# A change to a kernel

A Trainium2 kernel in Tile. Each change is traced through the code before it is run; then its result is given, and at the end why.

## The inputs

From the reference program:

~~~python
kernel_name = 'mk_adj_preln_d2_adj_512_cc55c8'
def setup_inputs(seed: int = 0):
    np.random.seed(seed)
    _w = jnp.asarray
    def _rec_inputs():
        import jax
        import jax.numpy as jnp
        _gk = jax.random.key(seed)
        x = -0.001547 + 1.001 * jax.random.normal(jax.random.fold_in(_gk, 1), (128, 128, 512), jnp.float32)
        _w = (1.0 + jnp.arange(128, dtype=jnp.float32)) ** -0.5
        _w = _w / _w.mean()
        _pij = jnp.clip(0.03125 * _w[:, None] * _w[None, :], 0.0, 1.0)
        _a = jax.random.uniform(jax.random.fold_in(_gk, 2), (128, 128)) < _pij
        _a = jnp.logical_or(_a, jnp.swapaxes(_a, -1, -2))
        _a = jnp.logical_or(_a, jnp.eye(128, dtype=bool))
        _af = _a.astype(jnp.float32)
        _af = _af * jax.random.uniform(jax.random.fold_in(_gk, 3), (128, 128), jnp.float32, 0.05, 0.237401)
        adj = _af
        return x, adj
    x, adj = _rec_inputs()
    def _L0_gnn_setup():
        import jax, jax.numpy as jnp
        import numpy as np
        key = jax.random.key(seed)
        k1, k2, k3, k4 = jax.random.split(key, 4)
        B, D, N = (4, 128, 512)
        scale = 1.0 / np.sqrt(2 * D)
        x = jax.random.normal(k1, (B, D, N), dtype=jnp.float32)
        W1 = jax.random.normal(k2, (D, D), dtype=jnp.float32) * scale
        W2 = jax.random.normal(k3, (D, D), dtype=jnp.float32) * scale
        b = jax.random.normal(k4, (D,), dtype=jnp.float32) * scale
        return {'x': x, 'W1': W1, 'W2': W2, 'b': b}
    _L0_gnn_all = _L0_gnn_setup()
    _L0_gnn_in = {k: v for k, v in _L0_gnn_all.items() if k in ('b', )}
    del _L0_gnn_all
    def _L1_gnn_setup():
        import jax, jax.numpy as jnp
        import numpy as np
        B, N, D = (4, 2048, 512)
        H, HD = (8, 64)
        key = jax.random.key(seed)
        ks = jax.random.split(key, 6)
        x = jax.random.normal(ks[0], (B, N, D), dtype=jnp.float32)
        adj = (jax.random.uniform(ks[1], (N, N)) < 0.1).astype(jnp.float32)
        adj = jnp.maximum(adj, jnp.eye(N, dtype=jnp.float32))
        s = 0.02
        Wq = jax.random.normal(ks[2], (D, H * HD), dtype=jnp.float32) * s
        Wk = jax.random.normal(ks[3], (D, H * HD), dtype=jnp.float32) * s
        Wv = jax.random.normal(ks[4], (D, H * HD), dtype=jnp.float32) * s
        bq = jnp.zeros((H * HD,), dtype=jnp.float32)
        bk = jnp.zeros((H * HD,), dtype=jnp.float32)
        bv = jnp.zeros((H * HD,), dtype=jnp.float32)
        return {'x': x, 'adj': adj, 'Wq': Wq, 'bq': bq, 'Wk': Wk, 'bk': bk, 'Wv': Wv, 'bv': bv}
    _L1_gnn_all = _L1_gnn_setup()
    _L1_gnn_in = {k: v for k, v in _L1_gnn_all.items() if k in ('Wq', 'bq', 'Wk', 'bk', 'Wv', 'bv', )}
    del _L1_gnn_all
    return {
        "x": x,
        "adj": adj,
        "L0_gnn_b": _L0_gnn_in["b"],
        "L1_gnn_Wq": _L1_gnn_in["Wq"],
        "L1_gnn_bq": _L1_gnn_in["bq"],
        "L1_gnn_Wk": _L1_gnn_in["Wk"],
        "L1_gnn_bk": _L1_gnn_in["bk"],
        "L1_gnn_Wv": _L1_gnn_in["Wv"],
        "L1_gnn_bv": _L1_gnn_in["bv"],
    }
~~~

## The kernel

This version passes the check below. Parts that the changes do not touch are left out, as marked.

~~~python
from contextlib import ExitStack
import concourse.bass as bass
import concourse.tile as tile
from concourse import mybir
from concourse.masks import make_identity
from concourse._compat import with_exitstack
F32 = mybir.dt.float32
I32 = mybir.dt.int32
AF = mybir.ActivationFunctionType
ALU = mybir.AluOpType
AX = mybir.AxisListType
PSUM = bass.MemoryType.PSUM
P = 128
G = 4
H, HD = 8, 64
HE = HD + 1
# ... lines 17 to 21 left out
def general(ctx, tc, x, b0_sb, bq_sb, bk_sb, bv_sb, w, W, adj_sb, adjT, ident, mhalf, out):
    nc = tc.nc
    for name in "qkv":
        nc.sync.dma_start(W[name], w[name].rearrange("(c p) f -> p c f", p=P))
    B, D, N = x.shape
    sb = ctx.enter_context(tc.tile_pool(name="gen", bufs=1))
    ps = ctx.enter_context(tc.tile_pool(name="gen_ps", bufs=1, space=PSUM))
    mask = sb.tile([P, D], F32, name="g_mask")
    nc.vector.tensor_scalar(mask, adj_sb, 0.0, -1e9, op0=ALU.is_equal, op1=ALU.mult)
    mask_h = mask.unsqueeze(1).to_broadcast([P, H, D])
    with tc.For_i(0, B) as b:
        xt = sb.tile([P, N], F32, name="g_x")
# ... lines 34 to 42 left out
        hn = sb.tile([P, N], F32, name="g_hn")
        nc.vector.tensor_scalar(hn, xt, mv[:, 0:1], 0.0, op0=ALU.subtract, op1=ALU.max)
        nc.scalar.activation(hn, hn, AF.Copy, scale=rstd)
        ph = ps.tile([P, NC, D], F32, name="g_ph")
        for c in range(NC):
            nc.tensor.transpose(ph[:, c, :], hn[:, c * P : (c + 1) * P], ident)
        hT = sb.tile([P, NC, D], F32, name="g_hT")
        nc.scalar.copy(hT, ph)
        pa = ps.tile([P, N], F32, name="g_pa")
# ... lines 52 to 55 left out
        nc.vector.tensor_scalar(c_sb, amax, b0_sb, 0.0, op0=ALU.add, op1=ALU.max)
        qkT = []
        for name, bias, scale in (("q", bq_sb, HD ** -0.5), ("k", bk_sb, 1.0)):
            t = sb.tile([P, NC, D], F32, name=f"g_{name}T")
            for f in range(NC):
                pp = ps.tile([P, D], F32, name="g_pp")
# ... lines 62 to 66 left out
                nc.vector.tensor_scalar(
                    t[:, f, :], pp, bias[:, f : f + 1], scale, op0=ALU.add, op1=ALU.mult
                )
            qkT.append(t)
        pv = ps.tile([P, N], F32, name="g_pa")
# ... lines 72 to 75 left out
        v = sb.tile([P, N], F32, name="g_v")
        nc.vector.tensor_add(v, pv, bv_sb)
        psc = ps.tile([P, 2, NC, D], F32, name="g_psc")
        for f in range(NC):
            for j in range(2):
                r = slice(j * HD, (j + 1) * HD)
# ... lines 82 to 84 left out
        w = sb.tile([P, H, D], F32, name="g_w")
        nc.vector.tensor_tensor(
            w, psc.rearrange("p j f d -> p (j f) d"), mask_h, op=ALU.add
# ... lines 88 to 91 left out
        for h in range(H):
            nc.scalar.activation(
                w[:, h, :], w[:, h, :], AF.Exp, bias=nmax[:, h : h + 1],
# ... lines 95 to 98 left out
        wT = sb.tile([P, H, D], F32, name="g_wT")
        for half in range(2):
            pw = ps.tile([P, NC, D], F32, name="g_ph")
# ... lines 102 to 104 left out
        pav = ps.tile([P, NC, 2, HD], F32, name="g_pav")
        for j in range(2):
            for f in range(NC):
                h = 2 * f + j
                nc.tensor.matmul(
                    pav[:, f, j, :], wT[:, j * NC + f, :], v[:, h * HD : (h + 1) * HD],
                    start=True, stop=True,
                )
        o = sb.tile([P, NC, 2, HD], F32, name="g_o")
        nc.vector.tensor_tensor(
            o, pav,
            rs.rearrange("p j f -> p f j").unsqueeze(3).to_broadcast([P, NC, 2, HD]),
            op=ALU.mult,
        )
        y = sb.tile([P, N], F32, name="g_y")
        nc.vector.scalar_tensor_tensor(
            y, xt, c_sb, o.rearrange("p f j d -> p (f j d)"), op0=ALU.add, op1=ALU.add
        )
        nc.sync.dma_start(out[bass.ds(b, 1)].rearrange("b p n -> p (b n)"), y)
@with_exitstack
def tile_adj_preln_d2(
    ctx: ExitStack,
    tc: tile.TileContext,
    x: bass.AP,
    adj: bass.AP,
    b0: bass.AP,
    wq: bass.AP,
    bq: bass.AP,
    wk: bass.AP,
    bk: bass.AP,
    wv: bass.AP,
    bv: bass.AP,
    out: bass.AP,
):
    nc = tc.nc
    B, D, N = x.shape
    NG = B // G
    T = G * D
    HT2 = T // 2
    const = ctx.enter_context(tc.tile_pool(name="const", bufs=1))
# ... lines 145 to 151 stand in the diff
    bv_sb = const.tile([P, N], F32, name="bv_sb")
    ident = const.tile([P, P], F32, name="ident")
    mhalf = const.tile([P, 1], F32, name="mhalf")
    adjT = const.tile([P, D], F32, name="adjT")
    live = const.tile([P, D], F32, name="live")
    RS = const.tile([P, B, H], F32, name="RS")
# ... lines 158 to 169 stand in the diff
        X, HN, TB, HT, HB, H2, QT, KT, C, AMAX, WA, RSTD, NMR, PR = ({} for _ in range(14))
        def bank(k):
            return ps.tile([P, 512], F32, name=f"bk{k}")
        def x_of(b):
            return X[b // 2][:, b % 2, :]
        def load(p):
            X[p] = xpool.tile([P, 2, N], F32, name="xp")
            nc.sync.dma_start(X[p], x[2 * p : 2 * p + 2].rearrange("b p n -> p b n"))
        def load_w(eng, name, h):
            src = dict(q=wq, k=wk, v=wv)[name]
            eng.dma_start(
                W[name][:, 2 * h : 2 * h + 2, :],
                src[2 * h * P : (2 * h + 2) * P].rearrange("(c p) f -> p c f", p=P),
            )
        nc.vector.memset(mhalf, -0.5)
        nc.scalar.dma_start(adj_sb, adj)
        for p in range(2):
            X[p] = xpool.tile([P, 2, N], F32, name="xp")
        for i in range(G):
            nc.sync.dma_start(x_of(i), x[i])
        nc.scalar.activation(live[:, 0:1], mhalf, AF.Copy)
        for name in "qkv":
            for h in range(2):
                load_w(nc.sync, name, h)
        nc.gpsimd.dma_start(b0_sb, b0.rearrange("(p o) -> p o", o=1))
        nc.gpsimd.dma_start(bq_sb, bq.rearrange("(c p) -> p c", p=P), allow_slow_non_contiguous=True)
        nc.gpsimd.dma_start(bk_sb, bk.rearrange("(c p) -> p c", p=P), allow_slow_non_contiguous=True)
        nc.gpsimd.dma_start(bv_sb, bv.rearrange("(o f) -> o f", o=1).to_broadcast([P, N]))
        for p in range(2, 5):
# ... lines 199 to 201 left out
        nc.gpsimd.memset(V[:, :, :, HD:HE], 1.0)
        pt = bank(0)
        nc.tensor.transpose(pt[:, :D], adj_sb, ident)
        nc.scalar.copy(adjT, pt[:, :D])
        live_h = live.unsqueeze(1).to_broadcast([P, NC, D])
        def norm(m):
            g, i = divmod(m, G)
            if i == 0:
                HT[g] = proj.tile([P, G, NC, D], F32, name="hT")
                AMAX[g] = stat.tile([P, G], F32, name="amax")
                C[g] = stat.tile([P, G], F32, name="c")
            if m < G:
                if m == 0:
                    O[0] = one.tile([P, G, N], F32, name="o")
                HN[m] = O[0][:, m]
            else:
                HN[m] = work.tile([P, N], F32, name="hn", bufs=3)
# ... lines 219 to 228 left out
        def norm_act(m):
            HN[m] = work.tile([P, N], F32, name="hn", bufs=3)
            neg = stat.tile([P, 1], F32, name="neg", bufs=2)
            sq = stat.tile([P, 1], F32, name="sq", bufs=2)
            nc.scalar.activation(HN[m], x_of(m), AF.Copy, scale=-1.0 / N, accum_out=neg)
            nc.scalar.activation(HN[m], x_of(m), AF.Square, bias=neg, accum_out=sq)
            ve = stat.tile([P, 1], F32, name="ve")
            nc.gpsimd.tensor_scalar(ve, sq, 1.0 / N, EPS, op0=ALU.mult, op1=ALU.add)
# ... lines 237 to 240 left out
        def norm_end(m, bv=True):
            nc.scalar.activation(HN[m], x_of(m), AF.Relu, scale=RSTD[m], bias=NMR[m])
            if m >= G and bv:
                add_bv(m)
        def add_bv(m):
            x_m = x_of(m)
            nc.gpsimd.tensor_tensor(x_m, x_m, bv_sb, op=ALU.add)
        def blocks(m):
            g, i = divmod(m, G)
# ... lines 250 to 254 left out
        def move(m):
            g, i = divmod(m, G)
# ... lines 257 to 263 left out
        def transposes(m):
            g, i = divmod(m, G)
            ph = bank(3 + i % 2).rearrange("p (c d) -> p c d", c=NC)
            for c in range(NC):
                nc.tensor.transpose(ph[:, c], HN[m][:, c * P : (c + 1) * P], ident)
            nc.scalar.copy(HT[g][:, i], ph)
        def adjacency(m):
            g, i = divmod(m, G)
            pa = bank(7 if g > 0 else 5 + i % 2)
            nc.tensor.matmul(pa, adjT, HN[m], start=True, stop=True)
            nc.vector.reduce_max(AMAX[g][:, i : i + 1], pa, axis=AX.X)
            if i == G - 1:
                nc.vector.tensor_scalar(C[g], AMAX[g], b0_sb, 0.0, op0=ALU.add, op1=ALU.max)
        def h_quarters(g):
            if g in HB:
                return
            t = HT[g]
            t1 = t[:, 2:4, 0:2]
            if g == 0:
                t1 = one.tile([P, 4, D], F32, name="h23").rearrange("p (t c) d -> p t c d", t=2)
            HB[g] = dict(
                t1=t1,
                b11=t[:, 0:2, 0:2], b12=t[:, 2:4, 0:2], b21=t[:, 0:2, 2:4], b22=t[:, 2:4, 2:4]
            )
        def h_sum(g, k):
            o, a, b = ("t3 b22 b12", "t1 b12 b11", "t2 b22 t1", "t4 b21 t2")[k].split()
            h_quarters(g)
            if o != "t1":
                HB[g][o] = one.tile([P, 2, 2, D], F32, name=f"hs{k}")
# ... lines 293 to 300 stand in the diff
                (t[:, 3], b[:, 1, 0], t[:, 2]),
            ):
                nc.gpsimd.tensor_tensor(o, x, y, op=ALU.subtract)
# ... lines 304 to 314 stand in the diff
                    (s[2], s[0], ALU.subtract, a[:, 0, 0]),
                    (s[1], a[:, 0, 0], ALU.subtract, a[:, 1, 0]),
                    (s[3], a[:, 0, 1], ALU.subtract, s[2]),
                ):
                    eng.tensor_tensor(o, x, y, op=op)
        def weight_sum(eng, n, k):
            if k == 0:
                w = W[n]
                WA[n] = dict(
                    a11=w[:, 0:2, 0:HT2], a21=w[:, 0:2, HT2:N],
                    a12=w[:, 2:4, 0:HT2], a22=w[:, 2:4, HT2:N],
                    **{f"s{j + 1}": WS[n][:, j] for j in range(4)},
                )
            o, a, op, b = ("s1 a21 + a22", "s2 s1 - a11", "s3 a11 - a21", "s4 a12 - s2")[k].split()
            eng.tensor_tensor(
                WA[n][o], WA[n][a], WA[n][b], op=ALU.add if op == "+" else ALU.subtract
            )
        def weight_sums(eng, n):
            for k in range(4):
                weight_sum(eng, n, k)
# ... lines 335 to 346 stand in the diff
                o = (QT if self.n == "q" else KT)[self.g]
# ... lines 348 to 368 stand in the diff
                if self.n == "v":
                    nc.scalar.copy(out, self.view(bank))
                    return
                bias = bq_sb if self.n == "q" else bk_sb
                for r in range(2):
                    nc.scalar.activation(
# ... lines 375 to 525 stand in the diff
            h = HT[0][:, 2 * t : 2 * t + 2]
            pq = bank(2 * t + f).rearrange("p (r n) -> p r n", r=2)
            for r in range(2):
                for c in range(NC):
                    nc.tensor.matmul(
                        pq[:, r, :], W["q"][:, c, (2 * f + r) * P : (2 * f + r + 1) * P],
                        h[:, :, c], start=r == 0 and c == 0, stop=r == 1 and c == NC - 1,
                        skip_group_check=True,
                    )
            for r in range(2):
                k = 2 * f + r
                nc.scalar.activation(
                    QT[0][:, k, t * HT2 : (t + 1) * HT2], pq[:, r], AF.Identity,
                    bias=bq_sb[:, k : k + 1],
                )
        def spare_tile():
            t = proj.tile([P, NQ, 2, NC, Q], F32, name="tb")
            return t.rearrange("p a i c r -> p (a i c r)")
        def scores(g):
            for i in range(G):
                psc = [bank(2 * i + j).rearrange("p (f d) -> p f d", f=NC) for j in range(2)]
                for f in range(NC):
                    for j in range(2):
                        r = slice(j * HD, (j + 1) * HD)
                        nc.tensor.matmul(
                            psc[j][:, f, :],
                            KT[g][r, f, i * D : (i + 1) * D],
                            QT[g][r, f, i * D : (i + 1) * D],
                            start=True, stop=True,
                        )
                w = w_of[g * G + i] = work.tile([P, 2, NC, D], F32, name="w")
                for j in range(2):
                    nc.scalar.activation(w[:, j], psc[j], AF.Exp, scale=HD ** -0.5)
        def mask(eng, b, j):
            w = w_of[b]
            eng.tensor_tensor(w[:, j], w[:, j], live_h, op=ALU.mult)
        def apply(g, n_last=G):
            o = O[g] = one.tile([P, G, N], F32, name="o")
            parts = []
            for i in range(G):
                b = g * G + i
                w = w_of.pop(b)
                if i % n_last == 0:
                    last = bank(7 if i == 0 else 0)
                main = bank(3 + i)
                for h in range(H):
                    pav, c = (main, h * HE) if h < H - 1 else (last, i % n_last * HE)
                    for k in range(2):
                        r = slice(k * HD, (k + 1) * HD)
# ... lines 575 to 578 left out
                parts.append((
                    main[:, 0 : 7 * HE].rearrange("p (h e) -> p h e", e=HE),
                    RS[:, b, 0:7],
                    o[:, i, 0 : 7 * HD].rearrange("p (h d) -> p h d", d=HD),
                ))
                if i % n_last == n_last - 1:
                    i0 = i + 1 - n_last
                    parts.append((
                        last[:, 0 : n_last * HE].rearrange("p (i e) -> p i e", e=HE),
                        RS[:, b + 1 - n_last : b + 1, 7],
                        o[:, i0 : i + 1, 7 * HD : N],
                    ))
            for po, rs, oo in parts:
                nc.vector.reciprocal(rs, po[:, :, HD])
                nc.vector.tensor_tensor(
                    oo, po[:, :, 0:HD],
                    rs.unsqueeze(2).to_broadcast([P, rs.shape[1], HD]), op=ALU.mult,
                )
        def add_c(b):
            x_b = x_of(b)
            nc.scalar.activation(x_b, x_b, AF.Identity, bias=C[b // G][:, b % G : b % G + 1])
        def residual(b, eng=nc.vector):
            y = O[b // G][:, b % G]
            eng.tensor_tensor(y, x_of(b), y, op=ALU.add)
            nc.sync.dma_start(out[b], y)
        def count(b0, b1):
            r = RS[:, b0:b1].rearrange("p b h -> p (b h)")
            ok = (spare_tile() if b0 == 0 else live)[:, 0 : (b1 - b0) * H]
            cnt = const.tile([P, 1], F32, name=f"cnt{len(CNT)}")
            CNT.append(cnt)
            nc.vector.tensor_single_scalar(ok, r, SUM_LO, op=ALU.is_ge)
            nc.vector.scalar_tensor_tensor(
                ok, r, SUM_HI, ok, op0=ALU.is_le, op1=ALU.mult, accum_out=cnt
# ... lines 612 to 622 stand in the diff
                norm(m)
                if m < 2:
                    norm_end(m)
            transposes(0)
            transposes(1)
            norm_end(2)
            norm_end(3)
            nc.vector.tensor_single_scalar(live, adjT, 0.0, op=ALU.not_equal)
            adjacency(0)
            adjacency(1)
            transposes(2)
            transposes(3)
            weight_sums(nc.gpsimd, "v")
            plain_q(0, 0)
            weight_sums(nc.vector, "k")
            for k in range(4):
                h_sum(0, k)
            adjacency(2)
            norm(G)
            norm_end(G)
            plain_q(0, 1)
            norm(G + 1)
            norm_end(G + 1)
            adjacency(3)
            plain_q(1, 0)
            blocks(G)
            blocks(G + 1)
            move(G + 1)
            plain_q(1, 1)
            k = Products(0, "k")
            more = {
                0: [(adjacency, G), (norm, G + 2), (norm_end, G + 2)],
                1: [(norm, G + 3), (norm_end, G + 3), (blocks, G + 2)],
                2: [(adjacency, G + 1)], 3: [(blocks, G + 3), (move, G + 3)],
                4: [(adjacency, G + 2)], 5: [(adjacency, G + 3)],
            }
            for s, p in enumerate((k.p1, k.p6, k.p2, k.p7, k.p5, k.p4, k.p3)):
                p()
                for f, m in more.get(s, ()):
                    f(m)
            weight_sums(nc.gpsimd, "q")
            weight_blocks(nc.gpsimd, "q")
            for g in range(NG):
                b = g * G
# ... lines 667 to 687 stand in the diff
                m = b + 2 * G
                if g + 1 < NG:
                    if g > 0:
                        blocks(m - 2)
                        blocks(m - 1)
                        move(m - 1)
                        for i in range(G):
                            residual(b - G + i, nc.gpsimd)
                    if m < B:
                        norm(m)
                        norm(m + 1)
                    else:
# ... lines 700 to 717 stand in the diff
                    if g + 3 < NG:
                        add(8, load, 2 * g + 6)
                else:
                    for k, s in enumerate((0, 0, 0, 0, 2, 2, 3, 4)):
                        add(s, mask, nc.vector, b + k // 2, k % 2)
                    for i, s in enumerate((0, 0, 0, 1)):
                        add(s, residual, b - G + i)
# ... lines 725 to 734 stand in the diff
                    for p in ps_:
                        p()
                    for f, *args in todo[s]:
                        f(*args)
            g = NG - 1
            apply(g, 2)
            count(B - 2 * G, B)
            for i in range(G):
                residual(g * G + i, nc.gpsimd if i < 2 else nc.vector)
            pc = bank(1)
            for k in range(2):
                nc.tensor.matmul(pc[0:1, 0:1], CNT[k], ones, start=k == 0, stop=k == 1)
            nc.scalar.copy(flag, pc[0:1, 0:1])
    with ExitStack() as c:
        fast(c)
    n_ok = nc.values_load(flag[0:1, 0:1])
    with tc.If(n_ok != B * D * H):
        with ExitStack() as c:
            w = dict(q=wq, k=wk, v=wv)
            general(c, tc, x, b0_sb, bq_sb, bk_sb, bv_sb, w, W, adj_sb, adjT, ident, mhalf, out)
_INS = [
    "x", "adj", "L0_gnn_b", "L1_gnn_Wq", "L1_gnn_bq", "L1_gnn_Wk", "L1_gnn_bk",
    "L1_gnn_Wv", "L1_gnn_bv",
]
_OUTS = [((128, 128, 512), "float32")]
def kernel(**inputs):
    import numpy as _np
    import concourse.bacc as _bacc
# ... lines 763 to 767 left out
    for name in _INS:
        a = _np.ascontiguousarray(inputs[name])
        arrays[f"in_{name}_dram"] = a
        args.append(nc.dram_tensor(f"in_{name}_dram", a.shape, _mybir.dt.from_np(a.dtype), kind="ExternalInput").ap())
    for i, (shape, dtype) in enumerate(_OUTS):
        dt = _mybir.dt.from_np(_np.dtype(dtype))
        args.append(nc.dram_tensor(f"out_{i}_dram", shape, dt, kind="ExternalOutput").ap())
# ... lines 775 to 779 left out
~~~

## The check

Each version is built for the chip and then run in the instruction-level simulator with its race detector on. The run must end, and the outputs must be finite and agree with the reference within bounds. A version can fail by a data race, a semaphore race, a deadlock, NaN or inf, wrong values, a read of memory that it has not written, or a refusal by the build. The simulator fills memory that was never written with NaN and refuses most reads of bytes that still belong to an earlier tile. Tile gives a tile its slot at its first write; tiles of one tag take their slots in the order in which the code first writes them, while other ready work may be reordered; a deadlock over slots is found when the kernel is built.

## Change 1, to the kernel above

~~~diff
--- before.py
+++ after.py
@@ -145,7 +145,9 @@
     adj_sb = const.tile([P, D], F32, name="adj_sb")
     W = {n: const.tile([P, NC, N], F32, name=f"w{n}_sb") for n in "qkv"}
     WS = {n: const.tile([P, 4, 2, N // 2], F32, name=f"s{n}_sb") for n in "qkv"}
-    WB = {n: const.tile([P, 3, 4, P], F32, name=f"ss{n}_sb") for n in "qkv"}
+    WB = {
+        n: const.tile([P, 4 if n == "v" else 3, 4, P], F32, name=f"ss{n}_sb") for n in "qkv"
+    }
     b0_sb = const.tile([P, 1], F32, name="b0_sb")
     bq_sb = const.tile([P, NC], F32, name="bq_sb")
     bk_sb = const.tile([P, NC], F32, name="bk_sb")
@@ -158,12 +160,13 @@
     ones = const.tile([P, 1], F32, name="ones")
     flag = const.tile([1, 1], I32, name="flag")
     V = const.tile([P, G, H, HE], F32, name="v")
+    U = const.tile([P, 3, 2, N // 2], F32, name="u")
+    T7 = const.tile([P, 2, N // 2], F32, name="t7")
     def fast(ctx):
         xpool = ctx.enter_context(tc.tile_pool(name="xpool", bufs=7))
         proj = ctx.enter_context(tc.tile_pool(name="proj", bufs=2))
         one = ctx.enter_context(tc.tile_pool(name="one", bufs=1))
         work = ctx.enter_context(tc.tile_pool(name="work", bufs=4))
-        tmp = ctx.enter_context(tc.tile_pool(name="tmp", bufs=2))
         stat = ctx.enter_context(tc.tile_pool(name="stat", bufs=6))
         ps = ctx.enter_context(tc.tile_pool(name="ps", bufs=1, space=PSUM))
         CNT, w_of, O = [], {}, {}
@@ -293,8 +296,9 @@
             nc.vector.tensor_sub(HB[g][o], HB[g][a], HB[g][b])
         def h_blocks(g, k):
             h_quarters(g)
-            b = HB[g]["t4 b22 b21 t1".split()[k]].rearrange("p t c d -> p c t d")
-            t = H2[g, k] = one.tile([P, 4, D], F32, name=f"h2{k}")
+            b = HB[g]["t4 b22 b21 t1 t3".split()[k]].rearrange("p t c d -> p c t d")
+            t = one.tile([P, 4, D], F32, name=f"h2{k}")
+            H2[g, k] = [t[:, e] for e in range(4)]
             for o, x, y in (
                 (t[:, 0:2], b[:, :, 1], b[:, 0]),
                 (t[:, 2], b[:, 1, 1], t[:, 0]),
@@ -304,11 +308,15 @@
         def w_blocks(n, k):
             if k < 3:
                 return [WB[n][:, k, e] for e in range(4)]
-            a = WA[n]["a21"]
-            return [a[:, e // 2, e % 2 * P : (e % 2 + 1) * P] for e in range(4)]
-        def weight_blocks(eng, n, ks=(3, 2, 0, 1)):
+            if k == 3:
+                a = WA[n]["a21"]
+                return [a[:, e // 2, e % 2 * P : (e % 2 + 1) * P] for e in range(4)]
+            if n == "v":
+                return [WB[n][:, 3, e] for e in range(4)]
+            return [WA[n][a][:, 0, P : 2 * P] for a in "a22 s4 a12 s1".split()]
+        def weight_blocks(eng, n, ks=(3, 2, 0, 1, 4)):
             for k in ks:
-                a = WA[n]["a22 s4 a12 s1".split()[k]].rearrange("p c (o f) -> p o c f", o=2)
+                a = WA[n]["a22 s4 a12 s1 s3".split()[k]].rearrange("p c (o f) -> p o c f", o=2)
                 s = w_blocks(n, k)
                 for o, x, op, y in (
                     (s[0], a[:, 1, 0], ALU.add, a[:, 1, 1]),
@@ -335,12 +343,15 @@
         class Products:
             def __init__(self, g, n):
                 self.g, self.n = g, n
-                self.fifth = False
+                self.run, self.five = {}, {}
                 self.k0 = 3 if n == "q" else 0
                 if n == "q":
                     QT[g] = one.tile([P, NC, T], F32, name="qT")
                 elif n == "k":
                     KT[g] = one.tile([P, NC, T], F32, name="kT")
+                o_t = "(o d) -> p {} o t d" if n == "v" else "(t d) -> p {} o t d"
+                r = "t" if n == "v" else "o"
+                self.bk = lambda x: x.rearrange(f"p {r} " + o_t.format(""), d=D)
             def dst(self, f, t):
                 if self.n == "v":
                     return V[:, 2 * t : 2 * t + 2, 4 * f : 4 * f + 4, 0:HD]
@@ -348,21 +359,18 @@
                 return o[:, 2 * f : 2 * f + 2, t * HT2 : (t + 1) * HT2]
             def view(self, ap):
                 return ap.rearrange("p r (h d) -> p r h d", d=HD) if self.n == "v" else ap
-            def mm(self, bank, a, b, first=False, between=None):
+            def mm(self, bank, a, b, first=False, parts=range(4)):
                 a, b = WA[self.n][a], HB[self.g][b]
-                for r in range(2):
-                    if r == 1 and between is not None:
-                        between()
-                    for c in range(2):
-                        if self.n == "v":
-                            lhs, rhs = b[:, r, c], a[:, c]
-                        else:
-                            lhs, rhs = a[:, c, r * P : (r + 1) * P], b[:, :, c]
-                        nc.tensor.matmul(
-                            bank[:, r, :], lhs, rhs,
-                            start=first and r == 0 and c == 0, stop=r == 1 and c == 1,
-                            skip_group_check=True,
-                        )
+                for i in parts:
+                    r, c = divmod(i, 2)
+                    if self.n == "v":
+                        lhs, rhs = b[:, r, c], a[:, c]
+                    else:
+                        lhs, rhs = a[:, c, r * P : (r + 1) * P], b[:, :, c]
+                    nc.tensor.matmul(
+                        bank[:, r, :], lhs, rhs, start=first and i == 0, stop=i == 3,
+                        skip_group_check=True,
+                    )
             def bank(self, k):
                 return bank(self.k0 + k).rearrange("p (r n) -> p r n", r=2)
             def biased(self, out, bank, f):
@@ -375,151 +383,171 @@
                         out[:, r], bank[:, r], AF.Identity,
                         bias=bias[:, 2 * f + r : 2 * f + r + 1],
                     )
-            def add(self, out, bank, more):
-                nc.vector.tensor_tensor(out, self.view(bank), self.view(more), op=ALU.add)
+            def more(self, to, what):
+                nc.vector.tensor_tensor(to, to, what, op=ALU.add)
             def p1(self):
                 self.a = self.bank(0)
                 self.mm(self.a, "a11", "b11", True)
-                self.pf = tmp.tile([P, 2, HT2], F32, name="p1a", bufs=1)
-                nc.scalar.copy(self.pf, self.a)
-                self.u = tmp.tile([P, 2, 2, HT2], F32, name="u")
+                self.u = U
+                nc.scalar.copy(self.u[:, 0], self.a)
                 if self.n == "v":
-                    nc.scalar.copy(self.u[:, 0], self.a)
+                    nc.scalar.copy(self.u[:, 1], self.a)
                 else:
-                    self.biased(self.u[:, 0], self.a, 1)
+                    self.biased(self.u[:, 1], self.a, 1)
             def add_pf(self, out, bank, f):
                 if self.n == "v":
-                    nc.vector.tensor_tensor(out, bank, self.pf, op=ALU.add)
+                    nc.vector.tensor_tensor(out, bank, self.u[:, 0], op=ALU.add)
                     return
                 bias = bq_sb if self.n == "q" else bk_sb
                 for r in range(2):
                     nc.vector.scalar_tensor_tensor(
-                        out[:, r], bank[:, r], bias[:, 2 * f + r : 2 * f + r + 1], self.pf[:, r],
-                        op0=ALU.add, op1=ALU.add,
+                        out[:, r], bank[:, r], bias[:, 2 * f + r : 2 * f + r + 1],
+                        self.u[:, 0, r], op0=ALU.add, op1=ALU.add,
                     )
+            def add(self, out, bank, more):
+                nc.vector.tensor_tensor(out, self.view(bank), self.view(more), op=ALU.add)
+            def p6a(self, parts=range(4)):
+                if 0 in parts:
+                    self.b = self.bank(1)
+                self.mm(self.b, "s2", "t2", True, parts)
+            def end6(self):
+                self.add_pf(self.u[:, 2], self.b, 0)
             def p6(self):
-                self.b = self.bank(1)
-                if self.fifth:
-                    self.mm(self.b, "s2", "t2", True, self.p5t)
-                else:
-                    self.mm(self.b, "s2", "t2", True)
-                    self.add_pf(self.u[:, 1], self.b, 0)
-            def p5s(self):
-                self.fifth = True
-                self.block_views()
-                self.c = self.bank(2)
-                self.scr = bank(6).rearrange("p (m k d) -> p m k d", m=2, k=2)
-                self.run = self.scr[:, 1, 0]
-                c = self.bk(self.c)
-                self.block(self.run, 3, 1)
-                self.block(c[:, 1, 1], 3, 5, start=True)
-                pf = self.bk(self.pf)
-                self.more(pf[:, 0, 0], self.run)
-                self.more(pf[:, 0, 1], c[:, 1, 1])
-            def p5t(self):
-                self.block(self.run, 3, 6)
-                self.more(self.bk(self.pf)[:, 0, 1], self.run)
-            def p5u(self):
-                self.block(self.run, 3, 7)
-                to = self.bk(self.pf)[:, 1]
-                self.more(to, self.run.unsqueeze(1).to_broadcast(to.shape))
-                self.add_pf(self.u[:, 1], self.b, 0)
+                self.p6a()
+                self.end6()
             def p2(self):
                 self.mm(self.a, "a12", "b21")
+                self.end2()
+            def end2(self):
                 self.biased(self.dst(0, 0), self.a, 0)
             def p7(self):
-                self.mm(self.b, "s3", "t3", between=self.p2b if self.fifth else None)
-                self.u3 = tmp.tile([P, 2, HT2], F32, name="u3", bufs=1)
-                self.add_pf(self.u3, self.b, 1)
-            def hb(self, k):
-                return HB[self.g]["t4 b22 b21 t1".split()[k]].rearrange("p t c d -> p c t d")
-            def block_views(self):
-                self.wa = [
-                    WA[self.n][k].rearrange("p c (o f) -> p o c f", o=2)
-                    for k in ("a22", "s4", "a12", "s1")
-                ]
-                self.s = [w_blocks(self.n, k) for k in range(4)]
-                o_t = "(o d) -> p {} o t d" if self.n == "v" else "(t d) -> p {} o t d"
-                r = "t" if self.n == "v" else "o"
-                self.ub = self.u.rearrange(f"p k {r} " + o_t.format("k"), d=D)
-                self.bk = lambda x: x.rearrange(f"p {r} " + o_t.format(""), d=D)
+                self.mm(self.b, "s3", "t3")
+                self.end7()
+            def end7(self):
+                self.add_pf(self.u[:, 0], self.b, 1)
+            def p5(self):
+                self.c = self.bank(2)
+                self.mm(self.c, "s1", "t1", True)
+                self.end5()
+            def end5(self):
+                self.add(self.dst(1, 1), self.c, self.u[:, 0])
+            def p4(self):
+                self.mm(self.b, "a22", "t4")
+                self.end4()
+            def end4(self):
+                self.add(self.dst(1, 0), self.b, self.u[:, 1])
+            def p3(self):
+                self.mm(self.c, "s4", "b22")
+                self.end3()
+            def end3(self):
+                self.add(self.dst(0, 1), self.c, self.u[:, 2])
+            def parts_of(self, k):
+                i = {4: 0, 3: 1, 2: 2, 5: 3, 7: 4}[k]
+                a = WA[self.n]["a22 s4 a12 s1 s3".split()[i]].rearrange("p c (o f) -> p o c f", o=2)
+                b = HB[self.g]["t4 b22 b21 t1 t3".split()[i]].rearrange("p t c d -> p c t d")
+                return a, b, w_blocks(self.n, i), H2[self.g, i]
             def block_mm(self, out, w, h, start=False):
                 lhs, rhs = (h, w) if self.n == "v" else (w, h)
                 nc.tensor.matmul(out, lhs, rhs, start=start, stop=True, skip_group_check=True)
-            def blocks_in(self, bank, k):
-                a, b, s, t = self.wa[k], self.hb(k), self.s[k], H2[self.g, k]
-                self.block_mm(bank[:, 0, 0], a[:, 0, 1], b[:, 1, 0])
-                self.block_mm(bank[:, 0, 1], s[3], b[:, 1, 1])
-                self.block_mm(bank[:, 1, 0], a[:, 1, 1], t[:, 3])
-            def block(self, out, k, m, start=False):
-                if m == 1:
-                    self.block_mm(out, self.wa[k][:, 0, 0], self.hb(k)[:, 0, 0], start=k != 1)
+            def inner(self, k):
+                x = self.bk({5: self.c, 3: self.c, 7: self.b, 4: self.b, 2: self.a}[k])
+                a, b, s, t = self.parts_of(k)
+                self.block_mm(x[:, 0, 0], a[:, 0, 1], b[:, 1, 0])
+                self.block_mm(x[:, 0, 1], s[3], b[:, 1, 1])
+                self.block_mm(x[:, 1, 0], a[:, 1, 1], t[3])
+            def sums(self, k):
+                if k == 5:
+                    self.c = self.bank(2)
+                    return self.scr[:, 1, 0], self.bk(self.c)[:, 1, 1]
+                if k in (3, 4):
+                    return self.scr[:, 0, 4 - k], self.scr[:, 1, 4 - k]
+                i = {2: (2, 5), 7: (0, 3)}[k][self.n != "q"]
+                x = bank(i)
+                return x[:, 0:D], x[:, D : 2 * D]
+            def first(self, k, start=False):
+                if k == 5:
+                    self.scr = bank(6).rearrange("p (m k d) -> p m k d", m=2, k=2)
+                a, b, s, t = self.parts_of(k)
+                self.run[k], self.five[k] = self.sums(k)
+                self.block_mm(self.run[k], a[:, 0, 0], b[:, 0, 0], start)
+                self.block_mm(self.five[k], s[0], t[0], k == 5)
+            def sixth(self, k):
+                a, b, s, t = self.parts_of(k)
+                self.block_mm(self.run[k], s[2], t[2])
+            def seventh(self, k):
+                a, b, s, t = self.parts_of(k)
+                self.block_mm(self.run[k], s[1], t[1])
+            def more(self, to, what):
+                while len(what.shape) < len(to.shape):
+                    what = what.unsqueeze(1)
+                nc.vector.tensor_tensor(to, to, what.to_broadcast(to.shape), op=ALU.add)
+            def to(self, k, o, t):
+                o_t = "(o d) -> p {} o t d" if self.n == "v" else "(t d) -> p {} o t d"
+                r = "t" if self.n == "v" else "o"
+                if k == 2:
+                    d = self.dst(0, 0)
+                    if self.n == "v":
+                        return d.rearrange("p t (o h) d -> p o t h d", o=2)[:, o, t]
+                    return d.rearrange("p o (t d) -> p o t d", t=2)[:, o, t]
+                if k == 5:
+                    return self.bk(self.u[:, 0])[:, o, t]
+                if k == 7:
+                    return self.t[:, o, t]
+                u = self.u[:, 1:3]
+                return u.rearrange(f"p k {r} " + o_t.format("k"), d=D)[:, :, o, t]
+            def add_blocks(self, k, o, t, m):
+                if k == 4:
+                    what = self.scr[:, 1 if m == 5 else 0]
+                    for i in range(2):
+                        for j in range(2):
+                            if (o == i or o == slice(0, 2)) and (t == j or t == slice(0, 2)):
+                                to = self.to(4, i, j)
+                                nc.vector.tensor_tensor(to, to, what, op=ALU.add)
+                    return
+                what = self.five[k] if m == 5 else self.run[k]
+                if self.n == "v" and k == 2:
+                    what = what.rearrange("p (h d) -> p h d", d=HD)
+                self.more(self.to(k, o, t), what)
+            def first_to(self, k):
+                if k == 7:
+                    self.t = self.bk(T7)
+                    nc.scalar.copy(self.t[:, 0, 0], self.run[7])
+                    nc.scalar.copy(self.t[:, :, 1], self.five[7].unsqueeze(1).to_broadcast([P, 2, D]))
+                    return
+                self.add_blocks(k, 0, 0, 1)
+                if k == 5:
+                    self.add_blocks(k, 0, 1, 5)
                 else:
-                    e = {5: 0, 6: 2, 7: 1}[m]
-                    self.block_mm(out, self.s[k][e], H2[self.g, k][:, e], start=start)
-            def more(self, to, what):
-                nc.vector.tensor_tensor(to, to, what, op=ALU.add)
-            def more2(self, o, t, what):
-                d = self.dst(0, 0)
-                if self.n == "v":
-                    d = d.rearrange("p t (o h) d -> p o t h d", o=2)
-                    what = what.rearrange("p (h d) -> p h d", d=HD)
-                else:
-                    d = d.rearrange("p o (t d) -> p o t d", t=2)
-                to = d[:, o, t]
-                if len(to.shape) > len(what.shape):
-                    what = what.unsqueeze(1).to_broadcast(to.shape)
-                self.more(to, what)
-            def p2a(self):
-                x = bank(2 if self.n == "q" else 5)
-                self.sum2, five = x[:, 0:D], x[:, D : 2 * D]
-                self.block(self.sum2, 2, 1)
-                self.block(five, 2, 5)
-                self.blocks_in(self.bk(self.a), 2)
-                self.biased(self.dst(0, 0), self.a, 0)
-                self.more2(0, 0, self.sum2)
-                self.more2(slice(0, 2), 1, five)
-            def p2b(self):
-                self.block(self.sum2, 2, 6)
-                self.more2(0, 1, self.sum2)
-            def p2c(self):
-                self.block(self.sum2, 2, 7)
-                self.more2(1, slice(0, 2), self.sum2)
-            def p43a(self):
-                for m in (1, 5):
-                    for k in range(2):
-                        self.block(self.scr[:, m // 5, k], k, m)
-                self.more(self.ub[:, :, 0, 0], self.scr[:, 0])
-                for o in range(2):
-                    self.more(self.ub[:, :, o, 1], self.scr[:, 1])
-            def p5(self):
-                if self.fifth:
-                    self.blocks_in(self.bk(self.c), 3)
-                else:
-                    self.c = self.bank(2)
-                    self.mm(self.c, "s1", "t1", True)
-                self.add(self.dst(1, 1), self.c, self.u3)
-            def p43b(self):
-                for k in range(2):
-                    self.block(self.scr[:, 0, k], k, 6)
-                self.more(self.ub[:, :, 0, 1], self.scr[:, 0])
-                for k, x in enumerate((self.b, self.c)):
-                    self.blocks_in(self.bk(x), k)
-                for k in range(2):
-                    self.block(self.scr[:, 0, k], k, 7)
-            def p43c(self):
-                for i in range(2):
-                    self.more(self.ub[:, :, 1, i], self.scr[:, 0])
-            def end4(self):
-                self.add(self.dst(1, 0), self.b, self.u[:, 0])
-            def end3(self):
-                self.add(self.dst(0, 1), self.c, self.u[:, 1])
-            def p4(self):
-                self.mm(self.b, "a22", "t4")
-                self.add(self.dst(1, 0), self.b, self.u[:, 0])
-            def p3(self):
-                self.mm(self.c, "s4", "b22")
-                self.add(self.dst(0, 1), self.c, self.u[:, 1])
+                    self.add_blocks(k, slice(0, 2), 1, 5)
+            def sixth_to(self, k):
+                self.add_blocks(k, 0, 1, 6)
+            def terms7(self, i):
+                u = self.u[:, i]
+                nc.gpsimd.tensor_tensor(u, u, T7, op=ALU.add)
+            def seventh_to(self, k):
+                if k == 7:
+                    nc.scalar.copy(self.t[:, 1, 0], self.run[7])
+                    self.add_blocks(7, 1, 1, 7)
+                    return
+                self.add_blocks(k, 1, slice(0, 2), 7)
+        def steps(p, tail):
+            t = tail + [lambda: None] * 8
+            return [
+                [t[0], p.p1],
+                [call(p.first, 5, True), call(p.first_to, 5), t[1], call(p.p6a, (0,)), call(p.first, 7, True), call(p.first_to, 7), call(p.p6a, (1,)), call(p.sixth, 5),
+                 call(p.sixth_to, 5), call(p.p6a, (2,)), call(p.seventh, 5), call(p.seventh_to, 5),
+                 call(p.sixth, 7), call(p.sixth_to, 7), call(p.p6a, (3,)), p.end6],
+                [call(p.first, 2, True), call(p.seventh, 7), call(p.seventh_to, 7), call(p.terms7, 0), call(p.inner, 2), p.end2,
+                 call(p.first, 4, True), call(p.first, 3), call(p.first_to, 2), call(p.first_to, 4), call(p.terms7, 1)],
+                [call(p.inner, 7), p.end7, call(p.inner, 5)],
+                [call(p.sixth, 2), call(p.sixth_to, 2), call(p.sixth, 4), call(p.sixth, 3), call(p.sixth_to, 4), p.end5],
+                [call(p.inner, 4), call(p.seventh, 2), call(p.seventh_to, 2), call(p.inner, 3),
+                 call(p.seventh, 4), call(p.seventh, 3), call(p.seventh_to, 4)],
+            ]
+        def later(p):
+            return [p.end4, p.end3]
+        def call(m, *a):
+            return lambda: m(*a)
         def plain_q(t, f):
             if t == 0 and f == 0:
                 QT[0] = one.tile([P, NC, T], F32, name="qT")
@@ -612,11 +640,12 @@
             )
         def next_norms(m):
             return {
-                0: [(norm_end, m, False), (norm_end, m + 1, False)],
-                1: [(blocks, m)], 2: [(blocks, m + 1)],
-                4: [(adjacency, m)], 5: [(move, m + 1)], 7: [(adjacency, m + 1), (norm_act, m + 2)],
-                8: [(norm_end, m + 2), (add_bv, m), (add_bv, m + 1)],
-                13: [(norm_act, m + 3)], 14: [(norm_end, m + 3)], 16: [(adjacency, m + 2)],
+                1: [(norm_end, m, False)], 3: [(norm_end, m + 1, False)],
+                4: [(adjacency, m)],
+                6: [(blocks, m)], 7: [(norm_act, m + 2)], 8: [(norm_end, m + 2, False)],
+                9: [(adjacency, m + 1)], 10: [(blocks, m + 1), (move, m + 1)], 11: [(add_bv, m)], 13: [(norm_act, m + 3)],
+                14: [(norm_end, m + 3, False), (add_bv, m + 1)], 15: [(add_bv, m + 2), (add_bv, m + 3)],
+                16: [(adjacency, m + 2)],
             }
         with tc.manual_schedule():
             for m in range(G):
@@ -667,21 +696,18 @@
                 if g > 0:
                     apply(g - 1)
                 scores(g)
-                part = []
+                part, tail = [], []
                 for p in [Products(g, "v")] + [Products(g + 1, n) for n in "qk" if g + 1 < NG]:
                     if p.n == "v" and g in (0, NG - 1):
-                        part += [[p.p1], [p.p6], [p.p2], [p.p7], [p.p5], [p.p4, p.p3]]
-                    else:
                         part += [
-                            [p.p1, p.p5s], [p.p6, p.p5u], [p.p2a], [p.p43a, p.p7], [p.p5, p.p2c],
-                            [p.p43b, p.p43c, p.end4, p.end3],
+                            [p.p1], [p.p6], [p.p2], [p.p7], [p.p5], [p.p4, p.p3],
                         ]
-                        if p.n == "v":
-                            part[5] = [p.p43b]
-                            late = [p.p43c, p.end4, p.end3]
-                if 0 < g < NG - 1:
-                    part[6] = [late[1]] + part[6] + [late[2]]
-                    part[7].insert(1, lambda: h_sum(g + 1, 3))
+                        continue
+                    part += steps(p, tail)
+                    tail = later(p)
+                    if p.n == "k":
+                        part[-1] += tail
+                        tail = []
                 todo = {s: [] for s in range(len(part))}
                 def add(s, *what):
                     todo[s].append(what)
@@ -700,18 +726,15 @@
                         count(0, b)
                     if 0 < g < NG - 1:
                         add(0, adjacency, m - 1)
-                    for k, s in enumerate((5, 5, 5, 6) if g > 0 else (4, 4, 4, 5)):
-                        if 0 < g and k == 2:
-                            add(s, late[0])
-                        if k < 3 or g == 0:
-                            add(s, h_sum, g + 1, k)
-                    for k, s in ((2, 4), (3, 5), (1, 5), (0, 7)):
+                    for k, s in enumerate((3, 4, 4, 5)):
+                        add(s, h_sum, g + 1, k)
+                    for k, s in ((3, 4), (4, 4), (2, 5), (1, 5), (0, 5)):
                         add(s, h_blocks, g + 1, k)
                     if g + 2 < NG:
                         for s, l in next_norms(m).items():
                             for what in l:
                                 add(s, *what)
-                    for k, s in enumerate((8, 9, 9, 10, 10, 13, 14, 15)):
+                    for k, s in enumerate((8, 8, 9, 9, 10, 10, 14, 14)):
                         add(s, mask, nc.gpsimd, b + k // 2, k % 2)
                     if g + 2 < NG:
                         add(0, load, 2 * g + 5)
@@ -725,10 +748,10 @@
                 for i in range(G):
                     add((2, 5, 9, 15)[i] if g + 1 < NG else i + 1, add_c, b + i)
                 if g == 0:
-                    for s, k in enumerate((3, 2, 0, 1)):
+                    for s, k in enumerate((3, 2, 0, 1, 4)):
                         add(s, weight_blocks, nc.vector, "k", (k,))
                     add(4, weight_blocks, nc.gpsimd, "v", (3, 2))
-                    add(15, weight_blocks, nc.gpsimd, "v", (0, 1))
+                    add(15, weight_blocks, nc.gpsimd, "v", (0, 1, 4))
                     for i in range(G):
                         add(15, add_bv, i)
                 for s, ps_ in enumerate(part):
~~~

### Trace

1. Hunks in order.
- `WB["v"]` grows from 3 to 4 slabs.
- Const tiles `U` [P,3,2,256] and `T7` [P,2,256] appear and pool `tmp` goes.
- `h_blocks` gains index 4 (t3, tile `h24`), and `H2` becomes a list of slices.
- `w_blocks`/`weight_blocks` gain index 4 (s3). For q and k its results go into quarters of a22, s4, a12 and s1.
- `Products` is rewritten: `u` is `U`, and product 7 is also split into blocks, with banks 0/3 for its sums and `T7` for its terms.
- `steps`, `later` and `call` are new.
- `next_norms` is retimed.
- The part list, `h_sum`, `h_blocks`, masks and weight blocks are retimed.

2. Space. Removed per partition: p1a 2048, u 2×4096, u3 2048, which is 12288. Added: U 6144, T7 2048, WB 2048, h24 2048, which is 12288. The net change is zero, so nothing new has to fit.

3. Names. `tmp` is used in no printed line after the change; the left-out lines cannot be checked. `call` is defined after `steps` but before any use. `more` is defined twice in the class; the later one, which broadcasts, wins. `inner` builds a dict that evaluates `self.a`, `self.b`, `self.c`. At `inner(2)` c exists from `sums(5)` and b from `p6a((0,))`. `self.to` and the local `to` do not clash.

4. Is a weight quarter destroyed while still needed? Index 4 for q/k writes `WA[n][a][:, 0, P : 2 * P]`, which is block [o=1,c=0] of a22, s4, a12, s1. The block products read a[:,0,0], a[:,0,1] and a[:,1,1] only. Block [1,0] is read inside `weight_blocks` for indices 3,2,0,1, which precede 4 in both the default order and the g=0 loop. Full q products are `plain_q`, all before `weight_blocks(nc.gpsimd, "q")`; the full k products of group 0 end before the loop. v, which does full products again at g=31, uses `WB[n][:, 3, e]`. `general` reloads W. The quarters are free.

5. Index maps. `parts_of`: 4→(a22,t4), 3→(s4,b22), 2→(a12,b21), 5→(s1,t1), 7→(s3,t3). These match the pairs in the full `mm` calls. In `first`/`sixth`/`seventh` the elements are 0, 2, 1, as the old `e = {5: 0, 6: 2, 7: 1}[m]`.

6. has_written bits. The Trainium skill's PSUM page says a starting matmul clears the bits of the whole bank on its quadrants.
- `first(5, True)` starts bank 6 at scr[:,1,0] and the c bank at c[1,1]; later `inner(5)` overwrites the other three blocks of c.
- `first(7, True)` starts its own bank; five follows without start onto clear bits and overwrites.
- `first(4, True)` starts bank 6 again, then scr[:,1,0], scr[:,0,1], scr[:,1,1] overwrite. Is run[5] in scr[:,1,0] still needed? `seventh_to, 5` lies in step 1, before.
- `p6a` starts only at i=0. The matmuls interleaved between its parts are in other banks (v: 3, 6 against b in 1).

No group's bits are lost.

7. Algebra over `U`. After p1, u0=P1 and u1=P1 (plus bias f=1 for q/k). Product 5 adds (0,0)=run, (0,1)=five+run6, (1,:)=run7 to u0, while five for (1,1) stays in c. `end6` then makes u2=P6+u0+bias0. `terms7(0)` follows `end6`, so T7 enters u0 but not u2, as needed: only dst(1,1) and dst(1,0) carry P7. `end7` makes u0=b+u0 in place, elementwise; `end5` adds c. `terms7(1)` puts T7 in u1, to which b with its P7 and P4 parts is added by `end4`. `end3` takes c (P5 and P3 parts) plus u2.

8. Is T7 fully written before use? [0,0] and [:,1] come in `first_to`, [0,1] is incremented in `sixth_to`, [1,0] is copied and [1,1] incremented in `seventh_to(7)`, and `terms7(0)` stands right after. All four blocks are covered. Operands of `terms7` are SBUF only, so GpSimd may take them; the PSUM reads are on Vector and Scalar.

9. Shapes. For k=4, `self.scr[:, 1]` is [P,2,D] and `to(4,i,j)` is u[:,1:3] at (o,t), [P,2,D]; scr index 0 is product 4 and u1, index 1 is product 3 and u2. `o == slice(0, 2)` compares equal for slices and false against integers, so the pairs (0,0), (all,1), (0,1), (1,all) come out. For v and k=2, run is split to [P,2,64], matching `dst(0,0)` after its rearrange.

10. Does the next product overwrite `U` early? Take g=5. Part 6 is [v.end4, q.p1]: u1 is read before p1 writes it, and u0 was last read by v.end5 in part 4. Part 7: q's `first_to 5` writes u0, v.end3 reads u2, and q.end6 writes u2 last. Parts 12–13 do the same for q to k. k's tail is appended to part 17. Tile adds the waits for these overlaps.

11. Banks with one slot each: is an old tile used after a new tile of its tag is written? v holds 0,1,2 plus 3 (sum 7), 5 (sum 2), 6. q.p1 takes 3 at part 6; v's sum 7 ended in part 2. q.c takes 5 in part 7; v's sum 2 ended in part 5. q's sum 7 takes 0; v.a ended at end2. q's sum 2 takes bank 2 in part 8; v.end3 was in part 7. k.p1 takes 0 at 12 and k.c bank 2 at 13; q's sum 2 ended in 11. k's sum 7 takes 3 (q.a ended in 8). k's sum 2 takes 5 at 14, after q.end3 in 13. Adjacency stays in 7. No tag crosses, so no slot cycle arises here.

12. Pool `one`. At g=5, `h_sum(6,0)` rewrites hs0 after part 3, where `inner(7)` reads t3 last. hs2 at step 4: t2 was last read by p6a. hs3 at step 5 comes after part 5. `h_blocks` 3 and 4 at step 4 follow `inner(5)`/`inner(7)`; 2, 1, 0 at step 5 follow `seventh` of 2, 3, 4. Inside step 4 the h_sums 1 and 2 come before, so t1 exists; t4 exists at step 5. At g=0 p7, p5, p4 and p3 keep the same order. q first reads them at part 7.

13. Retimed norms. `hn` has 3 slots: m written at step 1, m+1 at 3, m+2 at 7 (slot of m-1, last read by adjacency at step 0), m+3 at 13 (slot of m, read at 4 and 6). Next trip m+4 takes the slot of m+1, done at 10. `add_bv` runs once for each of m..m+3, always after its `norm_end` (8 and 14 for the last two). `move(m+1)` comes after blocks at 6 and 10, and HT[g] is dead after part 5. The bodies of `blocks`/`move` are left out.

14. v's index 4 at g=0 is done at step 15, before v's split products at g=1. Every `todo` key used fits 18 parts, or 6 at g=31.

15. Weighing: nothing found fails. The riskiest new access is the shared `U` across products, closed by `[t[0], p.p1]` and by `t[1]` standing before `p.end6`. The residue is left-out lines and fp32 rounding from one more split product. Forecast: it passes.

Verdict before the run: it passes the check (chance of passing: 84 in 100).

### Result

The version passed the check.

## Why change 1 passed

A near version deadlocked:

~~~text
DeadlockException: Deadlock detected!
Tile u_770 (needed by I-771, InstTensorCopy from kernel.py::391) is waiting for a slot of tag 'u' (without tag= or offset=, a tile's tag is its name) of pool 'tmp' (bufs=1); all of that tag's slots are held by u_658.
If the tiles on a line above must be live at the same time, raise bufs= for their tag or give some of them another tag.
  line 785, in kernel: with _tile.TileContext(nc) as tc:
~~~

From that version to this one (the hunks that bear on the fault; 8 others are left out):

~~~diff
--- before.py
+++ after.py
@@ -161,4 +161,6 @@
     flag = const.tile([1, 1], I32, name="flag")
     V = const.tile([P, G, H, HE], F32, name="v")
+    U = const.tile([P, 3, 2, N // 2], F32, name="u")
+    T7 = const.tile([P, 2, N // 2], F32, name="t7")
     def fast(ctx):
         xpool = ctx.enter_context(tc.tile_pool(name="xpool", bufs=7))
@@ -166,5 +168,4 @@
         one = ctx.enter_context(tc.tile_pool(name="one", bufs=1))
         work = ctx.enter_context(tc.tile_pool(name="work", bufs=4))
-        tmp = ctx.enter_context(tc.tile_pool(name="tmp", bufs=2))
         stat = ctx.enter_context(tc.tile_pool(name="stat", bufs=6))
         ps = ctx.enter_context(tc.tile_pool(name="ps", bufs=1, space=PSUM))
@@ -388,5 +389,5 @@
                 self.a = self.bank(0)
                 self.mm(self.a, "a11", "b11", True)
-                self.u = tmp.tile([P, 3, 2, HT2], F32, name="u", bufs=1)
+                self.u = U
                 nc.scalar.copy(self.u[:, 0], self.a)
                 if self.n == "v":
~~~

The easiest place to break is the handover from one product to the next. `steps` issues `[t[0], p.p1]` first and puts `t[1]`, the previous product's `end3`, only in the following list. So `p1` already writes `self.u` while the old `self.u[:, 2]` is still to be read.

The near version had `self.u = tmp.tile([P, 3, 2, HT2], F32, name="u", bufs=1)`. Each `p1` made a new tile whose first write needs the only slot, and where the previous product's tail was deferred, that slot was held until the old tile's `end3`, which stands later in the manual order. The message says this: `u_770`, needed by `I-771`, an `InstTensorCopy`, waits for the slot held by `u_658`. By the hunk's header, line 391 of the near version is `nc.scalar.copy(self.u[:, 0], self.a)`, the new tile's first write.

`self.u = U` keeps one const tile, so no product needs a fresh slot; only the ordering of overlapping accesses remains. `t[0]` (`end4`, reading `u[:, 1]`) precedes the rewrite of that slab. `p1` writes slabs 0 and 1 only, and `p.end6` rewrites slab 2 after `t[1]`.

The deciding rule, from the message and Tile's slot allocation, is that when all of a tag's slots are held, one must be freed before its next tile's first write.

On a chip. No chip run of this version is shown, and a pass in the simulator leaves that open.

The trace in hindsight. The forecast was right. Step 10 decided it: at g=5 it placed v.end4 before q.p1, and v.end3 before q.end6, which is the kind of overlap that deadlocked as a one-slot tile. It did not say that a const tile also avoids the slot wait. The pass settles, under this check, the doubts that step 15 left open: the left-out lines and fp32 rounding. Steps 3 and 13 leaned on left-out lines, step 13 on the bodies of `blocks` and `move`.

To carry over. When a scratch tile is made per product and one product's tail is issued after the next product's first write, check that its tag has a slot for both, or that one persistent tile is reused with every slab's last read placed before its rewrite.
